# A change to a kernel

A Trainium2 kernel in raw Bass. Each change is traced through the code before it is run; then its result is given, and at the end why.

## The inputs

From the reference program:

~~~python
kernel_name = 'mk_adaln_d1_jaxref_r4_b4c9d0'
~~~

The reference program's inputs, by name, type and shape:

~~~text
L0_attn_x: float32 [1, 4096, 256]
L0_attn_Wq: float32 [256, 256]
L0_attn_bq: float32 [256]
L0_attn_Wk: float32 [256, 256]
L0_attn_bk: float32 [256]
L0_attn_Wv: float32 [256, 256]
L0_attn_bv: float32 [256]
L0_attn_Wo: float32 [256, 256]
L0_attn_bo: float32 [256]
L0_ffn_gate_w: float32 [256, 8]
L0_ffn_gate_b: float32 [8]
L0_ffn_W1: float32 [8, 256, 1024]
L0_ffn_b1: float32 [8, 1024]
L0_ffn_W2: float32 [8, 1024, 256]
L0_ffn_b2: float32 [8, 256]
L0_c: float32 [1, 256]
L0_wmod: float32 [256, 1536]
~~~

## The kernel

This version passes the check below. Parts that the changes do not touch are left out, as marked.

~~~python
from contextlib import ExitStack
import concourse.bass as bass
from concourse import mybir
ALU = mybir.AluOpType
ACT = mybir.ActivationFunctionType
AX = mybir.AxisListType
F32 = mybir.dt.float32
BF16 = mybir.dt.bfloat16
U32 = mybir.dt.uint32
I32 = mybir.dt.int32
P = 128
S = 4096
D = 256
KD = D // P
H = 16
HD = D // H
GH = 4
G = H // GH
NT = S // P
C = 512
NC = S // C
CB = C // P
# ... lines 23 to 25 left out
PARTS = 3 * HD
E = 8
# ... lines 28 to 33 stand in the diff
ROOM_UP = 70.0
ROOM_DOWN = 60.0
# ... lines 36 to 39 left out
def stack_runs(order, rows=STACK):
# ... lines 41 to 48 left out
def load_stack(eng, to, parts, order, heads, tokens, done, rows=STACK):
    for row, of, n in stack_runs(order, rows):
        eng.dma_start(to[row:row + n], parts[of:of + n, heads, tokens]).then_inc(done, 16)
class Tally:
    def __init__(self, sem, base=0):
        self.sem, self.base, self.n = sem, base, 0
    def inc(self, ins):
        self.n += 1
        return ins.then_inc(self.sem, 1)
    def wait(self, eng):
        eng.wait_ge(self.sem, self.base + self.n)
def attention_inputs(nc, dram, keep):
    with ExitStack() as ctx:
        def sb(name, shape, dt):
            return ctx.enter_context(nc.sbuf_tensor(name, shape, dt))
        def psum(name, shape, dt):
            return ctx.enter_context(nc.psum_tensor(name, shape, dt))
        def sem(name):
            return ctx.enter_context(nc.semaphore(name))
        ident, gates, v, mod_cols = keep["ident"], keep["gates"], keep["v"], keep["mod_cols"]
# ... lines 69 to 113 left out
        dve_step = sem("dve_step")
        act_step = sem("act_step")
        pool_step = sem("pool_step")
# ... lines 117 to 137 left out
        block = ctx.enter_context(nc.Block())
        @block.sync
        def _(sp):
# ... lines 141 to 145 left out
            sp.wait_ge(pool_step, 2)
            sp.dma_start(dram["k_parts"][PARTS:PARTS + 3].rearrange("r h s -> (r h) s"),
                         ones_rows[:]).then_inc(ones_stored, 16)
            with sp.Fori(0, NC // 2) as it:
                for u in range(2):
                    for n, (parts, name, kept) in enumerate(
# ... lines 152 to 154 left out
                        sp.dma_start(to.rearrange("(a d) h s -> (d h) a s", a=3 * KD),
                                     parts[:, u].rearrange("p a m s -> p (a m) s")).then_inc(kept[u], 16)
            sp.wait_ge(ones_stored, 16)
            for u in range(2):
                sp.wait_ge(k_stored[u], 16 * (NC // 2 + 1))
                sp.wait_ge(q_stored[u], 16 * (NC // 2 + 1))
        @block.gpsimd
        def _(pool):
            nc.gpsimd.memset(ones_rows[:], 1.0).then_inc(pool_step, 1)
            nc.gpsimd.memset(ones[:], 1.0).then_inc(pool_step, 1)
            pool.wait_ge(pool_step, 2)
            nc.gpsimd.affine_select(out=keep["ident"][:], in_=ones[:], compare_op=ALU.is_equal, fill=0.0,
                                    base=0, pattern=[[-1, P]], channel_multiplier=1).then_inc(pool_step, 1)
            nc.gpsimd.affine_select(out=keep["ident_bf"][:], in_=ones[:], compare_op=ALU.is_equal, fill=0.0,
                                    base=0, pattern=[[-1, P]], channel_multiplier=1).then_inc(pool_step, 1)
# ... lines 170 to 172 left out
            nc.gpsimd.affine_select(out=keep["mask_kq"][:], in_=keep["mask_kq"][:], compare_op=ALU.is_ge, fill=MASKED,
                                    base=0, pattern=[[1, P]], channel_multiplier=-1).then_inc(pool_step, 1)
            nc.gpsimd.affine_select(out=keep["mask_qk"][:], in_=keep["mask_qk"][:], compare_op=ALU.is_ge, fill=MASKED,
                                    base=0, pattern=[[-1, P]], channel_multiplier=1).then_inc(pool_step, 1)
# ... lines 177 to 183 left out
        def _(act):
# ... lines 185 to 233 left out
        def _(pe):
# ... lines 235 to 359 left out
def score_shifts(nc, dram, keep):
    with ExitStack() as ctx:
        def sb(name, shape, dt):
            return ctx.enter_context(nc.sbuf_tensor(name, shape, dt))
        def psum(name, shape, dt):
            return ctx.enter_context(nc.psum_tensor(name, shape, dt))
        def sem(name):
            return ctx.enter_context(nc.semaphore(name))
# ... lines 368 to 371 left out
        HH = H // KD
        RING = 4
# ... lines 374 to 397 left out
        pool_step = sem("sh_pool_step")
# ... lines 399 to 403 left out
        dve_step = sem("sh_dve_step")
# ... lines 405 to 410 left out
        stored = sem("sh_stored")
        block = ctx.enter_context(nc.Block())
# ... lines 413 to 419 left out
        def _(sp):
            load(sp, 1, "q_parts")
            load_stack(sp, keep["k_rows"][:, 0:GH * S].rearrange("r (h s) -> r h s", h=GH), dram["k_parts"], K_TERM,
                       slice(0, GH), slice(0, S), keep["k_in"])
            for part in range(3):
                sp.wait_ge(parts_ready, part + 1)
                to = dram["q_parts"][PARTS + part].rearrange("h (t s) -> (h t) s", s=P)
                sp.dma_start(to.rearrange("(n p) s -> p n s", p=P), parts[:, part]).then_inc(stored, 16)
            sp.wait_ge(stored, 16 * 3)
        @block.gpsimd
        def _(pool):
            nc.gpsimd.memset(own[:], 1.0).then_inc(pool_step, 1)
            nc.gpsimd.memset(ones[:], 1.0).then_inc(pool_step, 1)
            pool.wait_ge(pool_step, 1)
            nc.gpsimd.affine_select(out=own[:], in_=own[:], compare_op=ALU.is_ge, fill=0.0, base=0,
                                    pattern=[[-HD, HH]], channel_multiplier=1).then_inc(pool_step, 1)
            pool.wait_ge(pool_step, 3)
            nc.gpsimd.affine_select(out=own[:], in_=own[:], compare_op=ALU.is_ge, fill=0.0, base=HD - 1,
                                    pattern=[[HD, HH]], channel_multiplier=-1).then_inc(pool_step, 1)
        @block.scalar
        def _(act):
            load(act, 0, "k_parts")
            for part in range(TOKEN_PARTS):
                for n in range(2):
                    act.wait_ge(high_in[n][part], 16 * KD)
                    if part >= 2:
                        act.wait_ge(norms_ready, part - 1)
                    nc.scalar.activation(square[n][:, part % 2], high[n][:, :, part * W:(part + 1) * W],
                                         ACT.Square).then_inc(squared, 1)
            act.wait_ge(bound2_ready, 1)
            nc.scalar.activation(bound[:], bound2[:], ACT.Sqrt).then_inc(bound_ready, 1)
# ... lines 451 to 536 left out
def row_maxima(nc, dram, keep):
    with ExitStack() as ctx:
        def sb(name, shape, dt):
            return ctx.enter_context(nc.sbuf_tensor(name, shape, dt))
        def psum(name, shape, dt):
            return ctx.enter_context(nc.psum_tensor(name, shape, dt))
        def sem(name):
            return ctx.enter_context(nc.semaphore(name))
        ident, ident_bf, mask = keep["ident"], keep["ident_bf"], keep["mask_qk"]
        U = GH * CB
# ... lines 547 to 554 left out
        chunk = sb("mx_chunk", [P, U], F32)
# ... lines 556 to 566 left out
        stored = sem("mx_stored")
# ... lines 568 to 570 left out
        GROUP_UNITS = units_before(NC) - GH
# ... lines 572 to 574 left out
        block = ctx.enter_context(nc.Block())
        @block.sync
        def _(sp):
            sp.sem_inc(stored, 16)
            needed = sp.value_load(keep["too_wide"][0:1, 0:1], min_val=0, max_val=1)
            with sp.If(needed > 0):
                with sp.Fori(0, G) as g:
                    with sp.Fori(0, NC) as tile:
                        r = g * NC + tile
                        sp.wait_ge(turned, r + 1)
                        load_stack(sp, q_rows[:], dram["q_parts"], Q_TERM, bass.ds(g * GH, GH),
                                   bass.ds(tile * C, C), q_in, rows=ROWS)
                        load_stack(sp, k_rows[:], dram["k_parts"], K_TERM, bass.ds(g * GH, GH),
                                   slice(0, S), k_in, rows=ROWS)
                        sp.wait_ge(cut, r * CUT + CUT + 1)
                        for part in range(3):
                            to = dram["q_parts"][PARTS + part, bass.ds(g * GH, GH), bass.ds(tile * C, C)]
                            sp.dma_start(to.rearrange("h (j q) -> h j q", q=P), parts[:, part, :]).then_inc(stored, 16)
                        sp.wait_ge(stored, r * 48 + 64)
                        sp.sem_inc(written, 1)
# ... lines 595 to 692 left out
def attention(nc, dram, keep):
    with ExitStack() as ctx:
        def sb(name, shape, dt):
            return ctx.enter_context(nc.sbuf_tensor(name, shape, dt))
        def psum(name, shape, dt):
            return ctx.enter_context(nc.psum_tensor(name, shape, dt))
        def sem(name):
            return ctx.enter_context(nc.semaphore(name))
        ident, ident_bf, mask, v, mixed = (keep[n] for n in ("ident", "ident_bf", "mask_kq", "v", "mixed"))
        CT = 32
        RING = CB
# ... lines 704 to 738 left out
        block = ctx.enter_context(nc.Block())
        @block.sync
        def _(sp):
# ... lines 742 to 764 left out
        def _(pool):
# ... lines 766 to 771 left out
            with pool.Fori(0, G) as g:
                def copy(n, kb, slot):
                    pool.wait_ge(pv_done, n + 1)
                    pool.sem_inc(slot_free, 1)
# ... lines 776 to 789 left out
        def _(pe):
# ... lines 791 to 818 left out
            pe.sem_inc(turned, 1)
            pe.sem_inc(pv_done, LAG)
# ... lines 821 to 823 left out
            with pe.Fori(0, G) as g:
                def tile_steps(tile, last):
# ... lines 826 to 832 left out
                    waiting = [(0, RING - 1, False), (0, 0, False)]
                    for i, (j, first, slot) in enumerate(steps):
# ... lines 835 to 842 left out
                        waiting.append((first, slot, i == 0))
# ... lines 844 to 855 left out
        def _(act):
            nc.scalar.activation(warm[:], ident[:, 0:1], ACT.Exp).then_inc(exped, 1)
            act.sem_inc(exped, 3)
            with act.Fori(0, G) as g:
                def exponentials(n, first, slot):
                    for half in range(2):
# ... lines 862 to 865 left out
                        nc.scalar.activation(probs[:, slot, heads, first:C], ps_s[:, half, :, first:C],
                                             ACT.Exp).then_inc(exped, 1)
# ... lines 868 to 878 left out
        def _(dve):
            nc.vector.memset(probs[:, RING - 1], 0.0).then_inc(ready, 1)
            nc.vector.memset(out_T[:], 0.0).then_inc(out_read, 1)
            dve.sem_inc(normed, 2)
            with dve.Fori(0, G) as g:
                def tile_out(tile, last):
                    n = dve.snap(g * GROUP_STEPS + steps_before(tile))
                    r = g * NC + tile
                    dve.wait_ge(pv_done, n + tile * CB + (len(first_steps(last)) + 2 * LAG))
                    dve.wait_ge(turned, r + 2)
                    nc.vector.tensor_copy(out_T[:], ps_o[:]).then_inc(out_read, 1)
                    dve.wait_ge(turned, r + 3)
                    heads = ps_t[:].rearrange("p j (h c) -> p j h c", h=GH)
                    nc.vector.reciprocal(inv[:], heads[:, :, :, HD]).then_inc(inverted, 1)
                    dve.wait_ge(inverted, r + 1)
                    to = mixed[:, bass.ds(tile * CB, CB), bass.ds(g * (GH * HD), GH * HD)]
                    nc.vector.tensor_tensor(to.rearrange("p j (h d) -> p j h d", h=GH), heads[:, :, :, 0:HD],
                                            inv[:].unsqueeze(3).to_broadcast([P, CB, GH, HD]),
                                            ALU.mult).then_inc(normed, 1)
                over_tiles(dve, tile_out)
def route(nc, dram, keep):
    with ExitStack() as ctx:
        def sb(name, shape, dt):
            return ctx.enter_context(nc.sbuf_tensor(name, shape, dt))
        def psum(name, shape, dt):
            return ctx.enter_context(nc.psum_tensor(name, shape, dt))
# ... lines 905 to 911 stand in the diff
        gate_w = sb("rt_gate_w", [P, KD, E], F32)
# ... lines 913 to 928 left out
        top = [sb(f"rt_top_{i}", [P, CB], F32) for i in range(2)]
        least = sb("rt_least", [P, CB], F32)
        order = sb("rt_order", [P, E], F32)
        both = sb("rt_both", [P, CB, E], BF16)
# ... lines 933 to 950 stand in the diff
        run = [sb(f"rt_run_{i}", [P, E], F32) for i in range(2)]
# ... lines 952 to 961 stand in the diff
        ps_t = psum("rt_ps_t", [P, KD, C], F32)
# ... lines 963 to 966 left out
        pool_step = sem("rt_pool_step")
        dve_step = sem("rt_dve_step")
# ... lines 969 to 976 left out
        sum_ready = sem("rt_sum_ready")
# ... lines 978 to 982 left out
        h_kept = sem("rt_h_kept")
# ... lines 984 to 991 stand in the diff
        pick_step = sem("rt_pick_step")
# ... lines 993 to 999 left out
        block = ctx.enter_context(nc.Block())
        def pairs(eng, body, begin, end):
            with eng.Fori(begin, end) as it:
                for u in range(2):
                    body(it * 2 + u, u, it)
# ... lines 1005 to 1018 stand in the diff
                             ).then_inc(keep["weights_in"], 16)
            def load_w2(e):
                e = bass.ds(e, 1)
                sp.dma_start(keep["w2"][:, e].rearrange("p e f d -> p (e f) d"),
                             dram["W2"][e].rearrange("e (f p) d -> p (e f) d", p=P)
                             ).then_inc(keep["weights_in"], 16)
# ... lines 1025 to 1041 stand in the diff
                           allow_small_or_imprecise_dtypes=True).then_inc(pool_step, 1)
            nc.gpsimd.iota(starts_at[:], pattern=[[P, NT]], base=0, channel_multiplier=0,
                           allow_small_or_imprecise_dtypes=True).then_inc(pool_step, 1)
            nc.gpsimd.iota(queue_start[:], pattern=[[QROWS, E]], base=0, channel_multiplier=0,
                           allow_small_or_imprecise_dtypes=True).then_inc(pool_step, 1)
            nc.gpsimd.iota(queue_end[:], pattern=[[QROWS, E]], base=0, channel_multiplier=0,
                           allow_small_or_imprecise_dtypes=True).then_inc(pool_step, 1)
            nc.gpsimd.memset(zeros[:], 0.0).then_inc(pool_step, 1)
# ... lines 1050 to 1061 stand in the diff
                                        bo_gated[:].unsqueeze(1).to_broadcast([P, CB, D]),
                                        ALU.add).then_inc(x_biased, 1)
            def scatter(c, u):
                pool.wait_ge(rows_placed, c + 1)
                pool.sem_inc(may_scatter, 1)
                for j in range(CB):
                    for i in range(2):
                        pool.indirect_dma_start(
                            dram["queue"], bass.IndirectOffsetOnAxis(ap=row_int[:, u, j, i:i + 1], axis=0),
                            xs[:, u, j, :], None).then_inc(scattered[u], 16)
# ... lines 1072 to 1079 left out
            for u in range(2):
                pool.wait_ge(scattered[u], PAIRS * SCATTERS)
        @block.tensor
        def _(pe):
            pe.wait_ge(w_in, 16 * 5)
            nc.tensor.transpose(ps_t[:, 0, 0:E * FF], b1_rows[:], ident[0:E * FF, 0:E * FF]).then_inc(b1_turned, 1)
            pe.wait_ge(bias_ready, 1)
# ... lines 1087 to 1093 stand in the diff
                for k in range(KD):
                    for j in range(CB):
# ... lines 1096 to 1144 left out
        def _(act):
# ... lines 1146 to 1150 left out
                          ).then_inc(w_in, 16)
# ... lines 1152 to 1158 stand in the diff
            act.sem_inc(xs_ready, CB)
            act.wait_ge(dve_step, 1)
# ... lines 1161 to 1165 left out
            def normalise(c, u, it):
                act.wait_ge(var_ready, c + 1)
                nc.scalar.activation(std[:], mean_var[:, :, 1], ACT.Sqrt, bias=eps[:, 0:1]).then_inc(std_ready, 1)
                act.wait_ge(norm_ready, c + 1)
# ... lines 1170 to 1176 stand in the diff
                act.wait_ge(scored, c + 1)
# ... lines 1178 to 1186 left out
                chunk_steps(u, u, 0)
# ... lines 1188 to 1195 stand in the diff
            step = Tally(dve_step)
            step.inc(nc.vector.memset(eps[:], EPS))
            dve.sem_inc(sum_ready, 2)
            dve.sem_inc(o_read, 1)
            dve.sem_inc(score_kept, 1)
            dve.wait_ge(w_in, 16 * 5)
            STEPS = 2
            first = step.n
            def sum_chunk(c, u):
                step = Tally(dve_step, c * STEPS + first)
                dve.wait_ge(projected, c + 2)
                nc.vector.tensor_tensor(gated[:], ps_o[:], gates[:, 0, :].unsqueeze(1).to_broadcast([P, CB, D]),
                                        ALU.mult).then_inc(o_read, 1)
                dve.wait_ge(o_read, c + 2)
                dve.wait_ge(x_biased, c + 1)
                chunk = mixed[:, bass.ds(c * CB, CB), :]
                nc.vector.tensor_tensor(chunk, gated[:], x_now[:, u], ALU.add).then_inc(sum_ready, 1)
                dve.wait_ge(sum_ready, c + 3)
                dve.sem_inc(sum_seen, 1)
# ... lines 1215 to 1220 left out
                dve.sem_inc(stats_seen, 1)
# ... lines 1222 to 1227 left out
                nc.vector.scalar_tensor_tensor(out=shift[:], in0=mean_var[:, :, 0], scalar=-1.0, in1=rstd[:],
                                               op0=ALU.mult, op1=ALU.mult).then_inc(norm_ready, 1)
                assert step.n == STEPS
            def route_chunk(c, u):
                step = Tally(pick_step, c * PICK_STEPS)
                blocks = bass.ds(c * CB, CB)
# ... lines 1234 to 1237 left out
                nc.vector.tensor_tensor(score[:], ps_g[:, 0:CB * E].rearrange("p (j e) -> p j e", e=E),
                                        gate_b[:].unsqueeze(1).to_broadcast([P, CB, E]),
                                        ALU.add).then_inc(score_kept, 1)
                dve.wait_ge(score_kept, c + 2)
                values = score
                for i in range(2):
                    step.inc(nc.vector.tensor_reduce(top[i][:], values[:], AX.X, ALU.max))
                    step.wait(dve)
                    step.inc(nc.vector.tensor_tensor(equal[:], values[:], wide(top[i][:]), ALU.is_equal))
                    step.wait(dve)
                    step.inc(nc.vector.tensor_tensor(equal[:], equal[:], experts, ALU.mult))
                    step.wait(dve)
# ... lines 1250 to 1255 stand in the diff
                                                                in1=score[:], op0=ALU.mult, op1=ALU.add))
                        step.wait(dve)
# ... lines 1258 to 1264 stand in the diff
                step.wait(dve)
                nc.vector.tensor_tensor(queue_end[:], queue_end[:], ps_r[:, CB * E:(CB + 1) * E], ALU.add
                                        ).then_inc(count_read, 1)
                for i in range(2):
                    step.inc(nc.vector.tensor_tensor(equal[:], rank[:], pick[i][:, blocks], ALU.mult))
                    step.wait(dve)
# ... lines 1271 to 1294 stand in the diff
                                             starts_at[:].unsqueeze(1).to_broadcast([P, E, NT]), ALU.is_gt))
            step.wait(dve)
            step.inc(nc.vector.tensor_reduce(tiles[:], filled, AX.X, ALU.add))
            step.wait(dve)
            sums, n, reach = tiles, 0, 1
            while reach < E:
                to = run[n % 2]
                step.inc(nc.vector.tensor_copy(to[:, 0:reach], sums[:, 0:reach]))
                step.inc(nc.vector.tensor_tensor(to[:, reach:], sums[:, reach:], sums[:, 0:E - reach], ALU.add))
                step.wait(dve)
                sums, n, reach = to, n + 1, reach * 2
            step.inc(nc.vector.tensor_tensor(start[:], sums[:], tiles[:], ALU.subtract))
# ... lines 1307 to 1344 stand in the diff
        def sb(name, shape, dt):
            return ctx.enter_context(nc.sbuf_tensor(name, shape, dt))
        def psum(name, shape, dt):
            return ctx.enter_context(nc.psum_tensor(name, shape, dt))
        def sem(name):
            return ctx.enter_context(nc.semaphore(name))
# ... lines 1351 to 1357 stand in the diff
        y = sb("ex_y", [P, 2, D], F32)
# ... lines 1359 to 1361 left out
        ps_y = [psum(f"ex_ps_y_{u}", [P, C], F32) for u in range(2)]
# ... lines 1363 to 1368 left out
        h_turned = sem("ex_h_turned")
# ... lines 1370 to 1376 stand in the diff
                for u in range(2):
                    body(it * 2 + (u + 1), (u + 1) % 2, it)
        @block.sync
        def _(sp):
# ... lines 1381 to 1386 stand in the diff
            load(1, 1)
            for e in range(E - 3, E):
                sp.dma_start(w2[:, e], dram["W2"][e].rearrange("(f p) d -> p f d", p=P)).then_inc(w2_in, 16)
            load(2, 0)
# ... lines 1391 to 1405 stand in the diff
                pe.wait_ge(x_in[u], loads * 16)
                pe.wait_ge(xT_ready, tile + 1)
                for k in range(KD):
                    ins = nc.tensor.transpose(ps_x[:, k * P:(k + 1) * P], x_tile[:, u, k * P:(k + 1) * P], ident[:])
                ins.then_inc(x_turned, 1)
            def first_layer(tile):
                e = pe.value_load(owner[0:1, bass.ds(tile, 1)], min_val=0, max_val=E - 1)
# ... lines 1413 to 1428 left out
            def second_layer(tile, u):
                e = pe.value_load(owner[0:1, bass.ds(tile, 1)], min_val=0, max_val=E - 1)
                pe.wait_ge(rectified, tile * FF + 2 * FF)
                pe.wait_ge(y_ready, tile + 1)
# ... lines 1433 to 1437 left out
            pe.wait_ge(keep["weights_in"], 16 * (1 + NC + E - 3))
# ... lines 1439 to 1443 left out
            def tile_steps(tile, u, it):
                first_layer(tile)
                second_layer(tile - 1, 1 - u)
                turn_rows(tile + 1, 1 - u, it + 2)
                turn_hidden(tile)
            over_queue(pe, tile_steps)
            second_layer(TILES - 1, (TILES - 1) % 2)
        @block.scalar
        def _(act):
            act.sem_inc(h_copied[0], 1)
# ... lines 1454 to 1459 stand in the diff
                for f in range(FF):
                    nc.scalar.activation(hT[:, f, :], ps_hT[:, f, :], ACT.Relu,
                                         bias=b1[:, bass.ds(e * FF + f, 1)]).then_inc(rectified, 1)
            tile_steps(0)
            over_queue(act, lambda tile, u, it: tile_steps(tile))
        @block.vector
        def _(dve):
            dve.sem_inc(h_copied[1], 1)
            dve.sem_inc(xT_ready, 1)
            dve.sem_inc(y_ready, 2)
            def modulate(tile):
                dve.wait_ge(x_turned, tile + 3)
                for k in range(KD):
# ... lines 1473 to 1559 stand in the diff
        keep = {"weights_in": outer.enter_context(nc.semaphore("weights_in"))}
        kept(outer, "ident", [P, P], F32)
        kept(outer, "gates", [P, 2, D], F32)
        kept(outer, "mod_cols", [P, 8], F32)
        kept(outer, "mixed", [P, NT, D], F32)
        with ExitStack() as inner:
# ... lines 1566 to 1568 left out
            keep["k_in"] = inner.enter_context(nc.semaphore("k_in"))
# ... lines 1570 to 1572 left out
            kept(inner, "k_rows", [STACK, 2 * GH * S], BF16)
# ... lines 1574 to 1576 left out
        kept(outer, "w1", [P, E, KD, FF * P], F32)
# ... lines 1578 to 1590 stand in the diff
    "gate_w": "L0_ffn_gate_w", "gate_b": "L0_ffn_gate_b", "W1": "L0_ffn_W1", "b1": "L0_ffn_b1",
    "W2": "L0_ffn_W2", "b2": "L0_ffn_b2", "c": "L0_c", "wmod": "L0_wmod",
# ... lines 1593 to 1598 left out
    arrays, dram = {}, {}
# ... lines 1600 to 1602 left out
        dram[name] = nc.dram_tensor(f"in_{name}", a.shape, mybir.dt.from_np(a.dtype), kind="ExternalInput").ap()
# ... lines 1604 to 1606 left out
~~~

## The check

Each version is built for the chip and then run in the instruction-level simulator with its race detector on. The run must end, and the outputs must be finite and agree with the reference within bounds. A version can fail by a data race, a semaphore race, a deadlock, NaN or inf, wrong values, a read of memory that it has not written, or a refusal by the build. The simulator fills memory that was never written with NaN and refuses most reads of bytes that still belong to an earlier tile.

## Change 1, to the kernel above

~~~diff
--- before.py
+++ after.py
@@ -28,6 +28,8 @@
 FF = 1024 // P
 TILES = (2 * S + E * (P - 1)) // P
 QROWS = S + P
+WIDTH = D + 3
+TOKEN, APART, FIRST = D, D + 1, D + 2
 MASKED = -3.0e38
 EPS = 1e-5
 FIRST_KEYS = 32
@@ -905,7 +907,7 @@
         def sem(name):
             return ctx.enter_context(nc.semaphore(name))
         ident, gates, mod_cols, mixed = (keep[n] for n in ("ident", "gates", "mod_cols", "mixed"))
-        xs = keep["w2"][:, E - 3].rearrange("p (u j) d -> p u j d", u=2)
+        xs = sb("rt_xs", [P, 2, CB, WIDTH], F32)
         m_now = keep["w2"][:, E - 2].rearrange("p (u j) d -> p u j d", u=2)
         spare = keep["w2"][:, E - 1]
         wo = sb("rt_wo", [P, KD, D], F32)
@@ -933,18 +935,15 @@
         rank = sb("rt_rank", [P, CB, E], F32)
         row_now = sb("rt_row_now", [P, CB, 2], F32)
         row_int = sb("rt_row_int", [P, 2, CB, 2], U32)
-        *pick, moved = (spare[:, i].rearrange("p (t e) -> p t e", e=E) for i in range(3))
+        pick = [spare[:, i].rearrange("p (t e) -> p t e", e=E) for i in range(2)]
         filled = spare[:, 3].rearrange("p (e t) -> p e t", e=E)
-        row_of = sb("rt_row_of", [P, NT, 2], F32)
-        apart = sb("rt_apart", [P, NT], F32)
+        token = sb("rt_token", [P, NT], F32)
         before_bf = sb("rt_before", [P, P], BF16)
         ones_bf = sb("rt_ones", [P, P], BF16)
-        ex = sb("rt_ex", [P, NT], F32)
-        den = sb("rt_den", [P, NT], F32)
         queue_start = sb("rt_queue_start", [P, E], F32)
         queue_end = sb("rt_queue_end", [P, E], F32)
         end_int = sb("rt_end_int", [1, E], I32)
-        zeros = sb("rt_zeros", [P, D], F32)
+        zeros = sb("rt_zeros", [P, WIDTH], F32)
         starts_at = sb("rt_starts_at", [P, NT], F32)
         count = sb("rt_count", [P, E], F32)
         tiles = sb("rt_tiles", [P, E], F32)
@@ -952,10 +951,10 @@
         start = sb("rt_start", [P, E], F32)
         offset = sb("rt_offset", [P, E], F32)
         offset_step = sb("rt_offset_step", [1, E], F32)
-        shift_by = sb("rt_shift_by", [P, NT], F32)
-        tile_no = sb("rt_tile_no", [1, TILES + 1], F32)
-        begun = sb("rt_begun", [1, TILES + 1, E], F32)
-        owner = sb("rt_owner", [1, TILES + 1], F32)
+        tile_no = sb("rt_tile_no", [P, TILES + 1], F32)
+        begun = keep["w2"][:, E - 3].rearrange("p f d -> p (f d)")[:, 0:(TILES + 1) * E].rearrange(
+            "p (t e) -> p t e", e=E)
+        owner = sb("rt_owner", [P, TILES + 1], F32)
         row = sb("rt_row", [1, TILES + 1], F32)
         ps_a = psum("rt_ps_a", [P, KD, C], F32)
         ps_o = psum("rt_ps_o", [P, CB, D], F32)
@@ -984,8 +983,7 @@
         scored = sem("rt_scored")
         score_kept = sem("rt_score_kept")
         b1_turned = sem("rt_b1_turned")
-        tops_ready = sem("rt_tops_ready")
-        ex_ready = sem("rt_ex_ready")
+        x_stored = sem("rt_x_stored")
         both_ready = sem("rt_both_ready")
         counted = sem("rt_counted")
         count_read = sem("rt_count_read")
@@ -1005,14 +1003,20 @@
         PAIRS = NC // 2
         W1_SHARE = E // NC
         SCATTERS = CB * 2 * 16
+        sum_v = dram["sums"][0:S].rearrange("(t p) d -> p t d", p=P)
         @block.sync
         def _(sp):
+            def store_sum(c):
+                chunk = bass.ds(c * CB, CB)
+                sp.dma_start(sum_v[:, chunk, :], mixed[:, chunk, :]).then_inc(x_stored, 16)
             def load(c, u, it):
                 chunk = bass.ds(c * CB, CB)
                 sp.wait_ge(m_turned, c + 1)
                 sp.dma_start(m_now[:, u], mixed[:, chunk, :]).then_inc(m_in[u], 16)
                 sp.wait_ge(sum_ready, c + 1)
                 sp.dma_start(x_now[:, u], x_v[:, chunk, :]).then_inc(x_in[u], 16)
+                if not isinstance(it, int) or it > 0:
+                    store_sum(c - 2)
                 share = bass.ds(c * W1_SHARE, W1_SHARE)
                 sp.dma_start(keep["w1"][:, share].rearrange("p e k f -> p (e k) f"),
                              dram["W1"][share].rearrange("e (k p) f -> p (e k) f", p=P)
@@ -1025,17 +1029,25 @@
             def load_more(c, u, it):
                 load(c, u, it)
                 load_w2(c)
-            pairs(sp, load_more, 0, PAIRS // 2)
+            for u in range(2):
+                load_more(u, u, 0)
+            pairs(sp, load_more, 1, PAIRS // 2)
             pairs(sp, load, PAIRS // 2, PAIRS)
             sp.dma_start(keep["b2"][:], dram["b2"].rearrange("(a e) d -> a e d", a=1).partition_broadcast(P)
                          ).then_inc(keep["weights_in"], 16)
             for e in range(NC // 2, E - 3):
                 load_w2(e)
+            sp.wait_ge(pool_step, 5)
+            sp.dma_start(dram["sums"][S:S + P, :], zeros[:, 0:D]).then_inc(x_stored, 16)
             sp.wait_ge(ends_ready, 1)
             for e in range(E):
                 end = sp.value_load(end_int[0:1, e:e + 1], min_val=e * QROWS, max_val=e * QROWS + S)
                 sp.dma_start(dram["queue"][bass.ds(end, P), :], zeros[:]).then_inc(ends_cleared, 16)
+            for u in range(2):
+                sp.wait_ge(sum_ready, NC + u + 1)
+                store_sum(NC - 2 + u)
             sp.wait_ge(ends_cleared, 16 * E)
+            sp.wait_ge(x_stored, 16 * (NC + 1))
         @block.gpsimd
         def _(pool):
             nc.gpsimd.iota(order[:], pattern=[[1, E]], base=-E, channel_multiplier=0,
@@ -1050,12 +1062,16 @@
             nc.gpsimd.iota(tile_no[:], pattern=[[1, TILES + 1]], base=0, channel_multiplier=0,
                            allow_small_or_imprecise_dtypes=True).then_inc(pool_step, 1)
             nc.gpsimd.memset(ones_bf[:], 1.0).then_inc(pool_step, 1)
-            pool.wait_ge(pool_step, 7)
+            nc.gpsimd.iota(token[:], pattern=[[P, NT]], base=1, channel_multiplier=1,
+                           allow_small_or_imprecise_dtypes=True).then_inc(pool_step, 1)
+            nc.gpsimd.iota(keep["spill"][:], pattern=[[0, 1]], base=S + 1, channel_multiplier=1,
+                           allow_small_or_imprecise_dtypes=True).then_inc(pool_step, 1)
+            pool.wait_ge(pool_step, 9)
             nc.gpsimd.affine_select(out=before_bf[:], in_=ones_bf[:], compare_op=ALU.is_gt, fill=0.0, base=0,
                                     pattern=[[1, P]], channel_multiplier=-1).then_inc(pool_step, 1)
             pool.wait_ge(w_in, 16 * 5)
             nc.gpsimd.tensor_tensor(bo_gated[:], bo_gated[:], gates[:, 0, :], ALU.mult).then_inc(pool_step, 1)
-            pool.wait_ge(pool_step, 9)
+            pool.wait_ge(pool_step, 11)
             def add_bias(c, u, it):
                 pool.wait_ge(x_in[u], it * 16 + 16)
                 nc.gpsimd.tensor_tensor(x_now[:, u], x_now[:, u],
@@ -1087,7 +1103,7 @@
             pe.sem_inc(m_turned, 2)
             pe.sem_inc(projected, 1)
             pe.sem_inc(scored, 1)
-            pe.wait_ge(pool_step, 9)
+            pe.wait_ge(pool_step, 11)
             def project(c, u, it):
                 pe.wait_ge(m_in[u], it * 16 + 16)
                 pe.wait_ge(a_kept, c + 1)
@@ -1152,7 +1168,7 @@
             act.dma_start(b1_rows[:], dram["b1"].rearrange("e (f p) -> (e f) p", p=P)).then_inc(w_in, 16)
             act.wait_ge(b1_turned, 1)
             nc.scalar.copy(keep["b1"][:], ps_t[:, 0, 0:E * FF]).then_inc(bias_ready, 1)
-            act.wait_ge(pool_step, 9)
+            act.wait_ge(pool_step, 11)
             act.sem_inc(a_kept, 1)
             act.wait_ge(bias_ready, 1)
             act.sem_inc(h_kept, 1)
@@ -1170,7 +1186,7 @@
                 if not isinstance(it, int) or it > 0:
                     act.wait_ge(scattered[u], it * SCATTERS)
                 for j in range(CB):
-                    nc.scalar.activation(xs[:, u, j, :], mixed[:, bass.ds(c * CB + j, 1), :].rearrange("p a d -> p (a d)"),
+                    nc.scalar.activation(xs[:, u, j, 0:D], mixed[:, bass.ds(c * CB + j, 1), :].rearrange("p a d -> p (a d)"),
                                          ACT.Identity, scale=rstd[:, j:j + 1],
                                          bias=shift[:, j:j + 1]).then_inc(xs_ready, 1)
                 act.wait_ge(x_turned, c + 1)
@@ -1188,8 +1204,6 @@
             pairs(act, chunk_steps, 1, PAIRS - 1)
             chunk_steps(NC - 2, 0, PAIRS - 1)
             normalise(NC - 1, 1, PAIRS - 1)
-            act.wait_ge(tops_ready, 1)
-            nc.scalar.activation(ex[:], apart[:], ACT.Exp).then_inc(ex_ready, 1)
             act.wait_ge(h_kept, NC + 1)
         @block.vector
         def _(dve):
@@ -1250,6 +1264,8 @@
                     step.inc(nc.vector.tensor_reduce(least[:], equal[:], AX.X, ALU.min))
                     step.wait(dve)
                     step.inc(nc.vector.tensor_tensor(pick[i][:, blocks], experts, wide(least[:]), ALU.is_equal))
+                    if i == 0:
+                        step.inc(nc.vector.tensor_copy(xs[:, u, :, FIRST], least[:]))
                     step.wait(dve)
                     if i == 0:
                         step.inc(nc.vector.scalar_tensor_tensor(out=masked[:], in0=pick[0][:, blocks], scalar=MASKED,
@@ -1258,7 +1274,8 @@
                         values = masked
                 nc.vector.tensor_tensor(both[:], pick[0][:, blocks], pick[1][:, blocks], ALU.add
                                         ).then_inc(both_ready, 1)
-                step.inc(nc.vector.tensor_tensor(apart[:, blocks], top[1][:], top[0][:], ALU.subtract))
+                step.inc(nc.vector.tensor_tensor(xs[:, u, :, APART], top[1][:], top[0][:], ALU.subtract))
+                step.inc(nc.vector.tensor_copy(xs[:, u, :, TOKEN], token[:, blocks]))
                 dve.wait_ge(counted, c + 1)
                 step.inc(nc.vector.tensor_tensor(rank[:], ps_r[:, 0:CB * E].rearrange("p (j e) -> p j e", e=E),
                                                  queue_end[:].unsqueeze(1).to_broadcast([P, CB, E]), ALU.add))
@@ -1271,24 +1288,21 @@
                     step.inc(nc.vector.tensor_reduce(row_now[:, :, i], equal[:], AX.X, ALU.add))
                     step.wait(dve)
                 nc.vector.tensor_copy(row_int[:, u], row_now[:]).then_inc(rows_placed, 1)
-                step.inc(nc.vector.tensor_scalar(row_of[:, blocks, :], row_now[:], 1.0, None, ALU.mult))
-                step.wait(dve)
                 dve.wait_ge(rows_placed, c + 1)
                 dve.wait_ge(count_read, c + 2)
                 assert step.n == PICK_STEPS
             def chunk_steps(c, u, it):
                 sum_chunk(c, u)
                 route_chunk(c - 1, 1 - u)
-            PICK_STEPS = 18
+            PICK_STEPS = 19
             dve.sem_inc(count_read, 1)
-            dve.wait_ge(pool_step, 9)
+            dve.wait_ge(pool_step, 11)
             sum_chunk(0, 0)
             chunk_steps(1, 1, 0)
             pairs(dve, chunk_steps, 1, PAIRS)
             route_chunk(NC - 1, 1)
             step = Tally(dve_step, first + NC * STEPS)
             nc.vector.tensor_copy(end_int[:], queue_end[0:1, :]).then_inc(ends_ready, 1)
-            dve.sem_inc(tops_ready, 1)
             step.inc(nc.vector.tensor_tensor(count[:], queue_end[:], queue_start[:], ALU.subtract))
             step.wait(dve)
             step.inc(nc.vector.tensor_tensor(filled, count[:].unsqueeze(2).to_broadcast([P, E, NT]),
@@ -1307,38 +1321,24 @@
             step.wait(dve)
             step.inc(nc.vector.scalar_tensor_tensor(out=offset[:], in0=start[:], scalar=float(P), in1=queue_start[:],
                                                     op0=ALU.mult, op1=ALU.subtract))
-            step.inc(nc.vector.tensor_tensor(begun[:], tile_no[:].unsqueeze(2).to_broadcast([1, TILES + 1, E]),
-                                             start[0:1, :].unsqueeze(1).to_broadcast([1, TILES + 1, E]), ALU.is_ge))
-            step.wait(dve)
-            step.inc(nc.vector.tensor_reduce(owner[:], begun[:], AX.X, ALU.add))
+            step.inc(nc.vector.tensor_tensor(begun, tile_no[:].unsqueeze(2).to_broadcast([P, TILES + 1, E]),
+                                             start[:].unsqueeze(1).to_broadcast([P, TILES + 1, E]), ALU.is_ge))
+            step.wait(dve)
+            step.inc(nc.vector.tensor_reduce(owner[:], begun, AX.X, ALU.add))
             step.inc(nc.vector.tensor_copy(offset_step[:, 0:1], offset[0:1, 0:1]))
             step.inc(nc.vector.tensor_tensor(offset_step[:, 1:], offset[0:1, 1:], offset[0:1, 0:E - 1], ALU.subtract))
             step.wait(dve)
-            step.inc(nc.vector.tensor_scalar(keep["owner"][:], owner[:], -1.0, None, ALU.add))
-            step.inc(nc.vector.tensor_tensor(begun[:], begun[:],
+            step.inc(nc.vector.tensor_scalar(keep["owner"][:], owner[0:1, :], -1.0, None, ALU.add))
+            step.inc(nc.vector.tensor_scalar(keep["owner_of"][:], owner[:], -1.0 - E, None, ALU.add))
+            step.inc(nc.vector.tensor_tensor(begun[0:1], begun[0:1],
                                              offset_step[:].unsqueeze(1).to_broadcast([1, TILES + 1, E]), ALU.mult))
             step.wait(dve)
-            step.inc(nc.vector.tensor_reduce(row[:], begun[:], AX.X, ALU.add))
-            step.wait(dve)
-            step.inc(nc.vector.scalar_tensor_tensor(out=row[:], in0=tile_no[:], scalar=float(P), in1=row[:],
+            step.inc(nc.vector.tensor_reduce(row[:], begun[0:1], AX.X, ALU.add))
+            step.wait(dve)
+            step.inc(nc.vector.scalar_tensor_tensor(out=row[:], in0=tile_no[0:1, :], scalar=float(P), in1=row[:],
                                                     op0=ALU.mult, op1=ALU.subtract))
             step.wait(dve)
             step.inc(nc.vector.tensor_scalar(keep["row_of_tile"][:], row[:], queue_end[0:1, E - 1:E], None, ALU.min))
-            for i in range(2):
-                step.inc(nc.vector.tensor_tensor(moved, pick[i], offset[:].unsqueeze(1).to_broadcast([P, NT, E]),
-                                                 ALU.mult))
-                step.wait(dve)
-                step.inc(nc.vector.tensor_reduce(shift_by[:], moved, AX.X, ALU.add))
-                step.wait(dve)
-                step.inc(nc.vector.tensor_tensor(row_of[:, :, i], row_of[:, :, i], shift_by[:], ALU.add))
-                step.wait(dve)
-            step.inc(nc.vector.tensor_copy(keep["slots"][:], row_of[:].rearrange("p t i -> p (t i)")))
-            dve.wait_ge(ex_ready, 1)
-            step.inc(nc.vector.tensor_scalar_add(den[:], ex[:], 1.0))
-            step.wait(dve)
-            step.inc(nc.vector.reciprocal(keep["share"][:, 0, :], den[:]))
-            step.wait(dve)
-            step.inc(nc.vector.tensor_tensor(keep["share"][:, 1, :], ex[:], keep["share"][:, 0, :], ALU.mult))
             step.wait(dve)
 def experts(nc, dram, keep):
     with ExitStack() as ctx:
@@ -1351,7 +1351,15 @@
         ident, mod_cols, w1, w2, b1, b2, owner = (
             keep[n] for n in ("ident", "mod_cols", "w1", "w2", "b1", "b2", "owner"))
         HALVES = FF * P // C
-        x_tile = sb("ex_x_tile", [P, 2, D], F32)
+        gates, owner_of, spill = keep["gates"], keep["owner_of"], keep["spill"]
+        x_tile = sb("ex_x_tile", [P, 2, WIDTH], F32)
+        sign = sb("ex_sign", [P, 1], F32)
+        padding = sb("ex_padding", [P, 1], F32)
+        lead = sb("ex_lead", [P, TILES], F32)
+        grown = sb("ex_grown", [P, TILES], F32)
+        den = sb("ex_den", [P, 1], F32)
+        share = sb("ex_share", [P, 1], F32)
+        answer_to = sb("ex_answer_to", [P, TILES], U32)
         xT = sb("ex_xT", [P, KD, P], F32)
         h = sb("ex_h", [P, FF * P], F32)
         hT = sb("ex_hT", [P, FF, P], F32)
@@ -1370,7 +1378,12 @@
         rectified = sem("ex_rectified")
         out_done = sem("ex_out_done")
         y_ready = sem("ex_y_ready")
-        y_stored = [sem(f"ex_y_stored_{u}") for u in range(2)]
+        y_added = sem("ex_y_added")
+        meta_step = sem("ex_meta_step")
+        meta_read = sem("ex_meta_read")
+        grown_ready = sem("ex_grown_ready")
+        share_step = sem("ex_share_step")
+        out_stored = sem("ex_out_stored")
         block = ctx.enter_context(nc.Block())
         def over_queue(eng, body, done=0):
             with eng.Fori(done, (TILES - 1) // 2) as it:
@@ -1381,6 +1394,8 @@
             sp.sem_inc(x_turned, 2)
             def load(tile, u):
                 sp.wait_ge(x_turned, tile + 1)
+                if not isinstance(tile, int) or tile >= 2:
+                    sp.wait_ge(meta_read, tile - 1)
                 row = sp.value_load(keep["row_of_tile"][0:1, bass.ds(tile, 1)], min_val=0, max_val=E * QROWS - P)
                 sp.dma_start(x_tile[:, u, :], dram["queue"][bass.ds(row, P), :]).then_inc(x_in[u], 16)
             load(0, 0)
@@ -1391,15 +1406,20 @@
             over_queue(sp, lambda tile, u, it: load(tile, u), done=1)
             load(TILES, TILES % 2)
             sp.wait_ge(x_in[TILES % 2], 16 * ((TILES + 1) // 2))
+            sp.wait_ge(y_added, 16 * TILES)
+            sp.dma_start(dram["out"].rearrange("a (p t) d -> p (a t d)", p=P),
+                         dram["sums"][0:S].rearrange("(p t) d -> p (t d)", p=P)).then_inc(out_stored, 16)
+            sp.wait_ge(out_stored, 16)
         @block.gpsimd
         def _(pool):
-            def store(tile, u):
+            for tile in range(TILES):
                 pool.wait_ge(y_ready, tile + 3)
-                pool.dma_start(dram["answers"][bass.ds(tile * P, P), :], y[:, u, :]).then_inc(y_stored[u], 16)
-            store(0, 0)
-            over_queue(pool, lambda tile, u, it: store(tile, u))
-            for u in range(2):
-                pool.wait_ge(y_stored[u], 16 * ((TILES + 1 - u) // 2))
+                if tile > 0:
+                    pool.wait_ge(y_added, 16 * tile)
+                pool.indirect_dma_start(dram["sums"],
+                                        bass.IndirectOffsetOnAxis(ap=answer_to[:, tile:tile + 1], axis=0),
+                                        y[:, tile % 2, :], None, compute_op=ALU.add).then_inc(y_added, 16)
+            pool.wait_ge(y_added, 16 * TILES)
         @block.tensor
         def _(pe):
             def turn_rows(tile, u, loads):
@@ -1454,6 +1474,9 @@
             act.sem_inc(rectified, FF)
             def tile_steps(tile):
                 e = act.value_load(owner[0:1, bass.ds(tile, 1)], min_val=0, max_val=E - 1)
+                act.wait_ge(meta_read, tile + 1)
+                nc.scalar.activation(grown[:, bass.ds(tile, 1)], lead[:, bass.ds(tile, 1)],
+                                     ACT.Exp).then_inc(grown_ready, 1)
                 act.wait_ge(hidden[0], tile + 1)
                 nc.scalar.copy(h[:, 0:C], ps_h[0][:]).then_inc(h_copied[0], 1)
                 act.wait_ge(h_turned, tile + 1)
@@ -1473,87 +1496,66 @@
                     ins = nc.vector.tensor_scalar(xT[:, k, :], ps_x[:, k * P:(k + 1) * P], mod_cols[:, 6 + k:7 + k],
                                                   mod_cols[:, 4 + k:5 + k], ALU.mult, ALU.add)
                 ins.then_inc(xT_ready, 1)
+            META = 3
+            def read_meta(tile, u):
+                step = Tally(meta_step, tile * META)
+                row = x_tile[:, u, :]
+                step.inc(nc.vector.tensor_scalar(sign[:], row[:, FIRST:FIRST + 1], owner_of[:, bass.ds(tile, 1)], 2.0,
+                                                 ALU.is_equal, ALU.mult))
+                step.inc(nc.vector.tensor_scalar(padding[:], row[:, TOKEN:TOKEN + 1], 0.0, spill[:, 0:1],
+                                                 ALU.is_equal, ALU.mult))
+                step.wait(dve)
+                step.inc(nc.vector.scalar_tensor_tensor(out=lead[:, bass.ds(tile, 1)], in0=sign[:], scalar=-1.0,
+                                                        in1=row[:, APART:APART + 1], op0=ALU.add, op1=ALU.mult))
+                nc.vector.scalar_tensor_tensor(out=answer_to[:, bass.ds(tile, 1)], in0=padding[:], scalar=-1.0,
+                                               in1=row[:, TOKEN:TOKEN + 1], op0=ALU.add,
+                                               op1=ALU.add).then_inc(meta_read, 1)
+                dve.wait_ge(meta_read, tile + 1)
+                assert step.n == META
             def copy_hidden(tile):
                 dve.wait_ge(hidden[1], tile + 1)
                 nc.vector.tensor_copy(h[:, C:2 * C], ps_h[1][:]).then_inc(h_copied[1], 1)
-            def answer(tile, u, stores):
+            SHARE = 3
+            def answer(tile, u):
                 e = dve.value_load(owner[0:1, bass.ds(tile, 1)], min_val=0, max_val=E - 1)
+                step = Tally(share_step, tile * SHARE)
+                dve.wait_ge(grown_ready, tile + 1)
+                step.inc(nc.vector.tensor_scalar_add(den[:], grown[:, bass.ds(tile, 1)], 1.0))
+                step.wait(dve)
+                step.inc(nc.vector.reciprocal(share[:], den[:]))
                 dve.wait_ge(out_done, tile + 1)
-                if not isinstance(stores, int) or stores > 0:
-                    dve.wait_ge(y_stored[u], stores * 16)
-                nc.vector.tensor_tensor(y[:, u, :], ps_y[u][:, 0:D],
-                                        b2[:, bass.ds(e, 1), :].rearrange("p a d -> p (a d)"),
-                                        ALU.add).then_inc(y_ready, 1)
+                if not isinstance(tile, int) or tile >= 2:
+                    dve.wait_ge(y_added, tile * 16 - 16)
+                step.inc(nc.vector.tensor_tensor(y[:, u, :], ps_y[u][:, 0:D],
+                                                 b2[:, bass.ds(e, 1), :].rearrange("p a d -> p (a d)"), ALU.add))
+                step.wait(dve)
+                nc.vector.scalar_tensor_tensor(out=y[:, u, :], in0=y[:, u, :], scalar=share[:, 0:1],
+                                               in1=gates[:, 1, :], op0=ALU.mult, op1=ALU.mult).then_inc(y_ready, 1)
+                assert step.n == SHARE
             modulate(0)
+            read_meta(0, 0)
             copy_hidden(0)
             modulate(1)
+            read_meta(1, 1)
             def tile_steps(tile, u, it):
                 copy_hidden(tile)
-                answer(tile - 1, 1 - u, it)
+                answer(tile - 1, 1 - u)
                 modulate(tile + 1)
+                if not isinstance(tile, int) or tile + 1 < TILES:
+                    read_meta(tile + 1, 1 - u)
             for tile in (1, 2):
                 tile_steps(tile, tile % 2, 0)
-            over_queue(dve, tile_steps, done=1)
-            answer(TILES - 1, (TILES - 1) % 2, (TILES - 1) // 2)
-def combine(nc, dram, keep):
-    with ExitStack() as ctx:
-        def sb(name, shape, dt):
-            return ctx.enter_context(nc.sbuf_tensor(name, shape, dt))
-        def sem(name):
-            return ctx.enter_context(nc.semaphore(name))
-        RING = 8
-        share, gates, mixed = keep["share"], keep["gates"], keep["mixed"]
-        answer = [sb(f"co_answer_{i}", [P, RING, D], F32) for i in range(2)]
-        fetched = [sem(f"co_fetched_{r}") for r in range(RING)]
-        stored = [sem(f"co_stored_{r}") for r in range(RING)]
-        dve_step = sem("co_dve_step")
-        summed = sem("co_summed")
-        out_v = dram["out"].rearrange("a (t p) d -> p (a t) d", p=P)
-        block = ctx.enter_context(nc.Block())
-        @block.gpsimd
-        def _(pool):
-            for t in range(NT):
-                if t >= RING:
-                    pool.wait_ge(stored[t % RING], 16 * (t // RING))
-                for i in range(2):
-                    pool.indirect_dma_start(answer[i][:, t % RING, :], None, dram["answers"],
-                                            bass.IndirectOffsetOnAxis(ap=keep["slots"][:, 2 * t + i:2 * t + i + 1],
-                                                                      axis=0)).then_inc(fetched[t % RING], 16)
-        @block.sync
-        def _(sp):
-            with sp.Fori(0, NT // RING) as it:
-                for r in range(RING):
-                    sp.wait_ge(summed, it * RING + (r + 1))
-                    sp.dma_start(out_v[:, bass.ds(it * RING + r, 1), :], answer[1][:, r:r + 1, :]
-                                 ).then_inc(stored[r], 16)
-            for r in range(RING):
-                sp.wait_ge(stored[r], 16 * (NT // RING))
-        @block.vector
-        def _(dve):
-            STEPS = 3
-            with dve.Fori(0, NT // RING) as it:
-                for r in range(RING):
-                    t = it * RING + r
-                    step = Tally(dve_step, t * STEPS)
-                    dve.wait_ge(fetched[r], it * 32 + 32)
-                    first, second = answer[0][:, r, :], answer[1][:, r, :]
-                    step.inc(nc.vector.tensor_scalar(first, first, share[:, 0, bass.ds(t, 1)], None, ALU.mult))
-                    step.wait(dve)
-                    step.inc(nc.vector.scalar_tensor_tensor(out=second, in0=second,
-                                                            scalar=share[:, 1, bass.ds(t, 1)], in1=first,
-                                                            op0=ALU.mult, op1=ALU.add))
-                    step.wait(dve)
-                    step.inc(nc.vector.tensor_tensor(second, second, gates[:, 1, :], ALU.mult))
-                    step.wait(dve)
-                    nc.vector.tensor_tensor(second, second,
-                                            mixed[:, bass.ds(t, 1), :].rearrange("p a d -> p (a d)"),
-                                            ALU.add).then_inc(summed, 1)
-                    assert step.n == STEPS
+            with dve.Fori(1, (TILES - 1) // 2 - 1) as it:
+                for u in range(2):
+                    tile_steps(it * 2 + (u + 1), (u + 1) % 2, it)
+            for tile in (TILES - 2, TILES - 1):
+                tile_steps(tile, tile % 2, 0)
+            answer(TILES - 1, (TILES - 1) % 2)
 def adaln_attention_experts(nc, dram):
     for name in ("k_parts", "q_parts"):
         dram[name] = nc.dram_tensor(name, (PARTS + STACK - ROWS, H, S), BF16).ap()
-    for name, rows in (("queue", E * QROWS), ("answers", TILES * P)):
-        dram[name] = nc.dram_tensor(name, (rows, D), F32).ap()
+    dram["queue"] = nc.dram_tensor("queue", (E * QROWS, WIDTH), F32).ap()
+    dram["sums"] = nc.dram_tensor("sums", (S + P, D), F32).ap()
     with ExitStack() as outer:
         def kept(ctx, name, shape, dt):
             keep[name] = ctx.enter_context(nc.sbuf_tensor("kept_" + name, shape, dt))
@@ -1578,13 +1580,12 @@
         kept(outer, "w2", [P, E, FF, D], F32)
         kept(outer, "b1", [P, E * FF], F32)
         kept(outer, "b2", [P, E, D], F32)
-        kept(outer, "slots", [P, 2 * NT], U32)
-        kept(outer, "share", [P, 2, NT], F32)
+        kept(outer, "owner_of", [P, TILES + 1], F32)
+        kept(outer, "spill", [P, 1], F32)
         kept(outer, "owner", [1, TILES + 1], I32)
         kept(outer, "row_of_tile", [1, TILES + 1], I32)
         route(nc, dram, keep)
         experts(nc, dram, keep)
-        combine(nc, dram, keep)
 INPUTS = {
     "x": "L0_attn_x", "Wq": "L0_attn_Wq", "bq": "L0_attn_bq", "Wk": "L0_attn_Wk", "bk": "L0_attn_bk",
     "Wv": "L0_attn_Wv", "bv": "L0_attn_bv", "Wo": "L0_attn_Wo", "bo": "L0_attn_bo",
~~~

### Trace

1. Hunks in order:
- Constants: WIDTH=259, TOKEN=256, APART=257, FIRST=258.
- Route buffers: `xs` gets its own buffer [P,2,CB,259]; `begun` moves into `w2[:, E-3]`; `token` is added; `tile_no` and `owner` grow to P rows; `row_of`, `apart`, `ex`, `den`, `shift_by` go.
- Route SP: `store_sum` to DRAM `sums`, spill rows zeroed, semaphore `x_stored`.
- Route Pool: two new iotas; waits 7→9 and 9→11.
- Route ACT: writes `xs[..., 0:D]`; the Exp is gone.
- Route DVE: three metadata columns written, PICK_STEPS 19, tail shortened.
- Experts: metadata, share and scatter-add into `sums`; final copy to `out`.
- `combine`, `answers`, `slots` and kept `share` are removed; `owner_of` and `spill` are added.

2. Pool counts. In order: order 1, starts_at 2, queue_start 3, queue_end 4, zeros 5, tile_no 6, ones_bf 7, token 8, spill 9. The affine_select makes 10 and the bo_gated multiply 11. Every `wait_ge(pool_step, 9)` became 11. SP's `wait_ge(pool_step, 5)` covers the zeros memset. All increments come from one queue, which the Trainium skill gives as FIFO, and GpSimd completion means the write landed on all eight cores. Counts agree.

3. Stores of sums. `sum_ready` starts at 2, so chunk c brings it to c+3. In `load(c)` the wait is c+1, which is exactly chunk c-2, the one stored. The loop stores 0..5 for c=2..7. The tail waits NC+u+1 = 9 and 10, matching chunks 6 and 7 (6+3, 7+3). With the spill rows that makes 9 DMAs, and the final wait is 16*(NC+1)=144. The row is t*128+p. The peeled `load_more(0)` and `load_more(1)` plus the loop from 1 to 2 still cover c=0..3, so w2 loads stay at 0..3, then 4. Slot 5 is free for `begun`: 72*8=576 of 2048 elements.

4. Does DVE overwrite `xs` columns while an old scatter reads them? For chunk 2, slot 0, ACT waits `scattered[0]` ≥ SCATTERS, which is all of chunk 0, before writing xs. PE then turns that xs, makes scores, and DVE reads `ps_g` for this chunk before writing FIRST. The DVE wait on the scores is in lines left out, but the read of `ps_g` was already there. The chain scattered → ACT → PE → DVE puts the writes after the scatter. Columns 256–258 are disjoint from ACT's 0:256. All 259 columns are written before `rows_placed`: FIRST and APART and TOKEN are counted in `step`, and the printed waits after `rank` cover them.

5. PICK_STEPS: 18, plus FIRST copy, plus TOKEN copy, APART replacing `apart`, minus `row_of` = 19. `least` is copied before the `step.wait` that precedes its rewrite at i=1, closing that hazard.

6. Values. `order` has base -E, so `least` = e-8. `owner_of` = owner-1-8 = e-8 as well, so the equality test matches. `start` is valid on all partitions only if the counts are; `queue_end` adds `ps_r` over [P,E], and `ones_bf` is P by P, so totals repeat on every row. lead = ±(top1-top0): the first choice gets 1/(1+exp(apart)), the second 1/(1+exp(-apart)), the old shares. exp of a positive gap overflows only past about 88; no printed line makes gate scores that far apart.

7. Padding. Queue ends hold 128 zero rows of width 259. There TOKEN=0, padding=4097+p, answer_to=4096+p, inside S+P. Real rows give token-1 = t*128+p. Are indices unique within one scatter, as the Trainium skill's DMA page requires? A tile belongs to one expert and a token enters each expert's queue once, while padding rows are one per partition. They are unique. Unused tiles read at `queue_end[E-1]`, all zeros.

8. Scatter-adds among themselves. The same page warns that accumulates in flight lose additions. Pool waits `y_added` ≥ 16*tile before tile's DMA, so only one is in flight. The initial `sums` stores were fully waited by `x_stored` in the preceding block. The last copy waits 16*71=1136. Its two access patterns both walk rows linearly.

9. Experts DVE trips. TILES = 9208//128 = 71. Peeled tiles 1,2; loop it=1..33 gives 3..68; then 69,70. `read_meta` runs for 0, 1, then tile+1 = 2..70, and is skipped at 71. Slots: tile=it*2+u+1 uses (u+1)%2, which agrees with parity.

10. `read_meta` order. `modulate(tile)` waits `x_turned`, which follows PE's wait on `x_in`, so x_tile has landed. sign and padding are waited by meta_step 3*tile+2; the third increment of the previous tile precedes its `meta_read`, which DVE waits. ACT reads `lead` after meta_read tile+1; the lead write is an earlier DVE instruction on the same FIFO queue. SP refills a slot after `meta_read` ≥ tile-1, that is, tile-2 read. Load(2) waits for 1, load(71) for 70.

11. `answer`. den is waited before reciprocal; y's first write is counted third and waited, which also covers reciprocal before `share` is read. Could the next reciprocal overwrite `share` while the last product reads it? The next den completes behind that product on the in-order queue and is waited first. Slot y[u] is rewritten after y_added ≥ 16*(tile-1): tile 2 waits 16, tile 0's add. PSUM operand is single in `ps_y`; the product has both inputs in SBUF from partition 0. U32 output by conversion has the shape of the I32 writes already there.

12. Cycle? ACT at tile t needs `read_meta(t)`, after DVE's `answer(t-2)` and `modulate(t)`. `answer(t-2)` needs `second_layer(t-2)`, whose relus ACT has already issued, and the add of tile t-4. `modulate(t)` needs PE's `turn_rows(t)`, following that second layer, and `load(t)`, which needs only meta t-2. Every edge points backwards.

13. Space. Route grows by `xs` 8288 bytes less `begun` 2304 and small arrays; the total cannot be formed, since several allocations are omitted. Route's kept arrays print about 171 KiB, leaving room under 208.

14. Forecast. No fault was followed to a failure. The riskiest access is the accumulating scatter into `sums`; `pool.wait_ge(y_added, 16 * tile)` closes it, with `y_added` waits on the y slots. Residual doubt is the unsummed SBUF space in route. The version should pass.

Verdict before the run: it passes the check (chance of passing: 81 in 100).

### Result

The version passed the check. It also gave the right result on a Trainium2 chip.

## Why change 1 passed

A near version read memory that it had not written, or went out of bounds:

~~~text
RuntimeError: Attempt to read data for sbuf tensor rt_xs (id: 95) accessed memory that's potentially conflicting with
  - sh_square_q (line 365, 
~~~

From that version to this one:

~~~diff
--- before.py
+++ after.py
@@ -29,5 +29,5 @@
 TILES = (2 * S + E * (P - 1)) // P
 QROWS = S + P
-WIDTH = D + 4
+WIDTH = D + 3
 TOKEN, APART, FIRST = D, D + 1, D + 2
 MASKED = -3.0e38
~~~

The change packs three metadata columns behind each row and scatters the whole row: `dram["queue"], ... xs[:, u, j, :], None`. That source names every column of `xs`, so every column needs a writer. `WIDTH = D + 3` is 259 and gives exactly that. ACT writes `xs[:, u, j, 0:D]`; DVE writes FIRST (258) with `tensor_copy(xs[:, u, :, FIRST], least[:])`, then APART (257) and TOKEN (256). The printed `step.wait(dve)` calls come before `rows_placed`, on which Pool waits.

The near version had `WIDTH = D + 4`. Columns 0 to 258 kept their writers; column 259 had none, yet the scatter still read it. The message names a read of `rt_xs` that may conflict with `sh_square_q`, an earlier tensor. The width is the only difference, so the pad column is the cause. That the read came from the scatter is likely but not shown, since the printed part of the message names no instruction.

The rule is the check's own: it refuses most reads of bytes that still belong to an earlier tile. The new buffer `xs = sb("rt_xs", [P, 2, CB, WIDTH], F32)` starts with none of its bytes written by route. What the pad would do on the chip is not run. The passing version gave the right result on a chip.

The trace in hindsight. Step 4 decided it: "All 259 columns are written before `rows_placed`" is the condition that the near version breaks. Step 14 instead ranked the scatter into `sums` as riskiest; the near run says nothing about that access.

Step 12 is false in "`load(t)`, which needs only meta t-2": `load` also has `sp.wait_ge(x_turned, tile + 1)`. With the initial 2, that is the turn of tile t-2, which meta t-2 already follows, so the absence of a cycle stands.

Step 4's chain ACT to PE to DVE rests on left-out lines, as it says in part, and step 6's totals repeating on every row rest on a left-out matmul. Step 13 left the space open; the passing build settles it.

To carry over. When a row is widened and a DMA sends it whole, list a writer for every column of the on-chip source before the transfer, padding included, above all when the source becomes a new buffer.
